# A change to a kernel

A Trainium2 kernel in raw Bass. Each change is traced through the code before it is run; then its result is given, and at the end why.

## The inputs

From the reference program:

~~~python
kernel_name = 'mk_gnn_ffn_d1_gnn_r8_481e9d'
~~~

The reference program's inputs, by name, type and shape:

~~~text
x: float32 [12500, 256]
src: int32 [200000]
dst: int32 [200000]
edge_weight: float32 [200000]
L0_gnn_W1: float32 [256, 256]
L0_gnn_b1: float32 [256]
L0_gnn_W2: float32 [256, 256]
L0_gnn_b2: float32 [256]
L0_ffn_W1: float32 [256, 1024]
L0_ffn_b1: float32 [1024]
L0_ffn_Wg: float32 [1024, 8]
L0_ffn_bg: float32 [8]
L0_ffn_Wd: float32 [8, 1024, 256]
L0_ffn_bd: float32 [8, 256]
~~~

## The kernel

This version passes the check below. Parts that the changes do not touch are left out, as marked.

~~~python
import concourse.bass as bass
from concourse import mybir
from contextlib import ExitStack
P = 128
def bass_gnn_then_routed_ffn(
    nc: bass.Bass,
    x: bass.AP,
    src: bass.AP,
    dst: bass.AP,
    edge_weight: bass.AP,
    gnn_W1: bass.AP,
    gnn_b1: bass.AP,
# ... lines 13 to 21 left out
):
    f32, i32, i16 = mybir.dt.float32, mybir.dt.int32, mybir.dt.int16
    ALU, ACT, AX = mybir.AluOpType, mybir.ActivationFunctionType, mybir.AxisListType
    N, C = x.shape
    E = dst.shape[0]
    HID = ffn_W1.shape[1]
    NX = ffn_Wg.shape[1]
    KC = C // P
    KH = HID // P
    T = 4
    GE = T * P
    W = 96
    SLOTS = 8
    HALF = SLOTS // 2
    ITERS = -(-E // (GE * SLOTS))
    NG = ITERS * SLOTS
    NH = NG // HALF
    NB = -(-N // P)
    LAST = N - (NB - 1) * P
    NPAD = NB * P
    LEAD = 3
    DEPTH = 5
    AGG = NPAD + W
    GCH = -(-NG // P)
    AHEAD = 4
    TBL = NG + AHEAD * HALF
    FULL_ROWS = E // GE
    LAST_EDGES = E - FULL_ROWS * GE
    BODY = (GCH - 1) * P
    TAILG = NG - BODY
    NT = NB + NX - 1
    QB = 4
    RING = 2 * QB
# ... lines 55 to 58 left out
    PG = P + NX
    PERB = 512 // PG
    FUSED = 2 * PERB
# ... lines 62 to 75 stand in the diff
    ctx = ExitStack()
    with ctx:
        def sb(name, shape, dt=f32):
            return ctx.enter_context(nc.sbuf_tensor(name, shape, dt))
        def ps(name, shape):
            return ctx.enter_context(nc.psum_tensor(name, shape, f32))
        def sem(name):
            return ctx.enter_context(nc.semaphore(name))
        aggT = sb("aggT", [P, KC, AGG])
        rows = sb("rows", [P, SLOTS, T, C])
        tdst = sb("tdst", [P, T, TBL])
        twgt = sb("twgt", [P, T, TBL])
        tsrc = sb("tsrc", [P, T, TBL], i16)
        idx = sb("idx", [P, AHEAD, HALF, T], i32)
        S = sb("S", [P, HALF, T, W])
        Sov = sb("Sov", [P, T, W])
# ... lines 92 to 98 left out
        identg = sb("identg", [P, KH, PG])
        b1col = sb("b1col", [P, KH])
        brow = sb("brow", [P, 2 * C + NX])
        zb = sb("zb", [P, C])
        ident = sb("ident", [P, P])
# ... lines 104 to 114 stand in the diff
        zexp = sb("zexp", [P, C])
        work = sb("work", [P, 16 * C])
        HT = work[:, 0:HID].rearrange("p (k n) -> p k n", k=KH)
        hid = work[:, HID:2 * HID].rearrange("p (k n) -> p k n", k=KH)
        payh = work[:, 2 * HID:3 * HID]
        w0 = 3 * HID
# ... lines 121 to 131 stand in the diff
        iota_w, tnum = iota_p[:, 0:W], iota_p[:, 0:NT]
        node = sb("node", [P, NB])
# ... lines 134 to 141 left out
        rdst_i, rsrc_i, rwgt, rdst, rsrc, rrel = table(0, i32), table(1, i32), table(2), table(3), table(4), table(5)
# ... lines 143 to 170 left out
        pB = ps("pB", [P, 1024])
        pC = ps("pC", [P, 1024])
        pOV = pZ[:, C:C + KC * W]
# ... lines 174 to 177 left out
        def group_sum(u):
            at = u % 2 * C
            return pA[:, u // 2, at:at + KC * W]
        block = ctx.enter_context(nc.Block())
        s_held = {e.engine: sem(f"held_{n}") for n, e in
                  (("sync", nc.sync), ("pool", nc.gpsimd), ("dve", nc.vector), ("act", nc.scalar))}
# ... lines 184 to 208 stand in the diff
        s_gath = [[sem(f"rows_gathered_{l}_{i}") for i in range(SLOTS)] for l in range(2)]
        s_S = [sem(f"S_ready_{l}") for l in range(2)]
        s_mm = [sem(f"group_multiplied_{l}") for l in range(2)]
        s_add = [sem(f"group_added_{l}") for l in range(2)]
        s_ovS = [sem(f"overflow_S_ready_{l}") for l in range(2)]
        s_ovmm = [sem(f"overflow_multiplied_{l}") for l in range(2)]
        s_ovadd = [sem(f"overflow_added_{l}") for l in range(2)]
# ... lines 216 to 224 left out
        s_h1st = sem("h1_stored")
# ... lines 226 to 264 left out
        def need(eng, semaphore, value):
            if isinstance(value, int) and value < 1:
                return
            eng.wait_ge(semaphore, value)
        def hold(eng, semaphore, value):
            if isinstance(value, int) and value < 1:
                return
            eng.wait_ge(semaphore, value)
            if not isinstance(value, int):
                eng.sem_inc(s_held[eng.engine], 1)
        class Steps:
            def __init__(self, eng, semaphore):
                self.eng, self.sem, self.base, self.n = eng, semaphore, 0, 0
            def then(self, ins, own=False):
                self.n += 1
                ins.then_inc(self.sem, 1)
                (hold if own else need)(self.eng, self.sem, self.base + self.n)
# ... lines 282 to 284 left out
        def runs(eng, count):
            yield 0
            with eng.Fori(1, count - 1) as i:
                yield i
            yield count - 1
# ... lines 290 to 293 left out
        def half_flags(eng, h):
            v = eng.value_load(regs[0:1, bass.ds(h, 1), 0], min_val=0, max_val=(1 << 17) - 1)
            return v >> 16, (v >> 8) & 255, v & 255
        def overflow_windows(eng, g):
            ws = eng.value_load(wins[0:1, bass.ds(g, 1), 0], min_val=0, max_val=NG * P)
            we = eng.value_load(wins[0:1, bass.ds(g, 1), 1], min_val=0, max_val=NG * P)
            return ws, we
        def ticks(eng, start, end, tick):
            with eng.If(start < end):
                with eng.Fori(start, end) as j:
                    tick(nc.s_assert_within(j, 0, NB - 1, skip_runtime_bounds_check_because=
# ... lines 305 to 346 stand in the diff
            for at, frm in ((0, gnn_b1), (C, gnn_b2), (2 * C, ffn_bg)):
                n = frm.shape[0]
# ... lines 349 to 352 left out
            sp.sem_inc(s_free[0], 1)
# ... lines 354 to 398 left out
        def _(pool):
# ... lines 400 to 407 left out
            pool.affine_select(out=flip[:, :], in_=ones[:, :], compare_op=ALU.is_equal, fill=0.0, base=-(P - 1),
                               pattern=[[1, P]], channel_multiplier=1).then_inc(s_const, 1)
            pool.affine_select(out=upto[:, :], in_=zeros[:, 0, :], compare_op=ALU.is_gt, fill=-1.0, base=0,
                               pattern=[[1, P]], channel_multiplier=-1).then_inc(s_const, 1)
            for t in (tdst, twgt, tsrc):
                pool.memset(t[:, :, NG:TBL], 0.0).then_inc(s_tbl_clear, 1)
            for to, pattern, base, per_lane in ((woff, [[W, KWIN + 1]], 0, 0),
                                                (prefer, [[-1, NX]], NX, 0), (iota_p, [[1, P]], 0, 0),
# ... lines 416 to 449 stand in the diff
                hold(pool, s_ids, t + 1)
                pool.indirect_dma_start(payx[:, q, :], None, pay_d,
                                        bass.IndirectOffsetOnAxis(ids[:, r:r + 1], 0)).then_inc(s_pg[q], 16)
            def scatter(t, q, r):
                hold(pool, s_o, t + 3)
                pool.indirect_dma_start(out, bass.IndirectOffsetOnAxis(ids[:, r:r + 1], 0), obuf[:, q, :],
                                        None, bounds_check=N - 1, oob_is_err=False).then_inc(s_out[q], 16)
# ... lines 457 to 466 left out
        def _(act):
            def copy_table(n):
                c = n % GCH
# ... lines 470 to 502 stand in the diff
                hold(act, s_z[layer], j + 1)
                act.activation(stage[:, :, :], aggT[:, :, block_of(j)],
                               ACT.Copy).then_inc(s_stage[layer], 1)
            def exponent(layer, j):
                act.wait_ge(s_zb[layer], j + 2)
                act.wait_ge(s_elu[layer], j + 1)
                act.activation(zneg[:, :], zb[:, :], ACT.Relu, scale=-1.0).then_inc(s_zneg[layer], 1)
                act.wait_ge(s_zneg[layer], j + 1)
                act.activation(zexp[:, :], zneg[:, :], ACT.Exp, scale=-1.0).then_inc(s_zexp[layer], 1)
            def tick1(j, h):
                if flows(0, j):
                    stage_block(0, j, h)
                exponent(0, j)
                if flows(0, j):
                    hold(act, s_stage[0], j + 2)
                    act.activation(aggT[:, :, block_of(j)], zeros[:, :, :], ACT.Copy).then_inc(s_blkclear, 1)
            def tick2(j, h):
# ... lines 520 to 531 left out
                act.activation(payh[:, FUSED * P:], pT[:, C:C + (KH - FUSED) * P], ACT.Copy).then_inc(s_payc, 1)
                if flows(4, j):
                    act.wait_ge(s_hb, j + 2)
                    act.wait_ge(s_log, j + 2)
# ... lines 536 to 544 stand in the diff
                        ticks(act, start, end, lambda j: (tick1, tick2)[layer](j, h))
                _, start, end = half_flags(act, NH)
# ... lines 547 to 553 left out
            GATE, NUM = per_node(4), per_node(12)
# ... lines 555 to 564 left out
            def copy_half(t, b2):
                act.wait_ge(s_eT, t + 1)
                act.wait_ge(s_y, t + 1)
                act.activation(HTx[:, b2, 0:KH // 2, :],
                               (pB, pC)[b2][:, 0:512].rearrange("p (k n) -> p k n", k=KH // 2),
                               ACT.Copy).then_inc(s_eTa, 1)
# ... lines 571 to 574 left out
        @block.vector
        def _(dve):
# ... lines 577 to 600 stand in the diff
                tc.then(v.tensor_scalar(Qi, Di, 5, None, ALU.arith_shift_right))
                tc.then(v.tensor_copy(Q, Qi))
                tc.then(v.tensor_scalar(D, Q, 21846.0, None, ALU.mult))
# ... lines 604 to 653 stand in the diff
            tc.then(v.tensor_copy(NVf[:, 0:NG], pROW[1]))
            tc.then(v.tensor_scalar(HIr[:, 0:NG], NVf[:, 0:NG], float(W), float(W - 1), ALU.mult, ALU.add))
# ... lines 656 to 669 left out
            tc.then(v.tensor_reduce(A[:, 0:NH], HIr[:, 0:NG].rearrange("o (h g) -> o h g", g=HALF),
                                    axis=AX.X, op=ALU.max))
# ... lines 672 to 674 left out
                A, B, d = B, A, 2 * d
            tc.then(v.tensor_copy(R[:, 0:NH], A[:, 1:NH + 1]))
# ... lines 677 to 682 stand in the diff
            tc.then(v.tensor_tensor(FL, INC4[:, :, HALF - 1], STA4[:, :, 0], ALU.subtract))
            tc.then(v.tensor_scalar(FL, FL, 1.0, 65536.0, ALU.min, ALU.mult))
            tc.then(v.memset(FLX[:, NH:NH + 1], 0.0))
            tc.then(v.tensor_tensor(FLX[:, 1:NH + 1], FLX[:, 1:NH + 1], A[:, 0:NH], ALU.add))
# ... lines 687 to 693 stand in the diff
            for sm in (s_zb[0], s_zb[1], s_xn2, s_hb, s_elu[0], s_elu[1], s_var2, s_xTc, s_lg):
                dve.sem_inc(sm, 1)
            dve.sem_inc(s_o, 2)
            dve.wait_ge(s_const, NCONST)
            dve.wait_ge(s_tcopied, 3 * GCH)
            dve.wait_ge(s_tbl_clear, 3)
            dve.wait_ge(s_regs, 1)
            dve.wait_ge(s_aggclear, 2)
            def build_S(layer, g, half):
                dve.wait_ge(s_mm[layer], g + (SLOTS - HALF + 1))
                for t in range(T):
                    last = v.tensor_scalar(S[:, half, t, :], iota_w[:, :], tdst[:, t, bass.ds(g, 1)],
                                           twgt[:, t, bass.ds(g, 1)], ALU.is_equal, ALU.mult)
                last.then_inc(s_S[layer], 1)
# ... lines 708 to 725 left out
            def bases_of(h, u):
                pair = dve.value_load(regs[0:1, bass.ds(h, 1), 1 + u // 2], min_val=0,
                                      max_val=(1 << 2 * PACK) - 1)
                return [nc.s_assert_within(one, 0, N - 1, skip_runtime_bounds_check_because=
                                           "a dst is below the number of nodes")
                        for one in (pair & ((1 << PACK) - 1), pair >> PACK)]
            def wide_groups(layer, h):
                hold(dve, s_add[layer], HALF * h + HALF)
                for u in range(0, HALF, 2):
# ... lines 735 to 751 stand in the diff
                dve.wait_ge(s_elu[layer], j + 1)
                v.tensor_tensor(zb[:, :], pZ[:, 0:C], brow[:, layer * C:(layer + 1) * C], ALU.add)\
                 .then_inc(s_zb[layer], 1)
            def elu(layer, j, to):
                dve.wait_ge(s_zexp[layer], j + 2)
                v.tensor_scalar(zexp[:, :], zexp[:, :], -1.0, None, ALU.add).then_inc(s_eln[layer], 1)
# ... lines 758 to 762 left out
            def tick1(j):
                z_biased(0, j)
                elu(0, j, hout).then_inc(s_elu[0], 1)
# ... lines 766 to 775 left out
            def tick2(j):
# ... lines 777 to 796 left out
                if flows(1, j):
# ... lines 798 to 800 left out
                    v.tensor_tensor(x1, zb[:, :], xb, ALU.add).then_inc(s_elu[1], 1)
                    dve.wait_ge(s_elu[1], j + 2)
                    bc.then(v.bn_stats(bstat[:, :], x1), own=True)
                    v.bn_aggr(bmv[:, :], bstat[:, :]).then_inc(s_var2, 1)
# ... lines 805 to 810 stand in the diff
                    for at in range(AHEAD):
                        stage_idx(layer, at, at)
                    tc.then(v.memset(pC[:, :], 0.0))
# ... lines 814 to 827 stand in the diff
                if layer == 0:
                    tick1(NB)
# ... lines 830 to 836 left out
            DL, EX, SC, OH, CNT, INC, PL = (gate(n) for n in range(7))
            MX, EM, SM, RS, GATE, SMX, VAL, AT, FARV, PLACE, TIL, LAN, NUM = (per_node(n) for n in range(13))
# ... lines 839 to 858 left out
            HB = NB // 2
# ... lines 860 to 939 left out
            dve.wait_ge(s_out[0], 16 * (NT // QB))
            output(NT - 1, 0)
        @block.tensor
        def _(pe):
            mm = nc.tensor.matmul
# ... lines 945 to 950 stand in the diff
                at = NG - c * P - cnt
                for to, vector in zip(pROW, (gvec(0), gvec(3))):
# ... lines 953 to 971 stand in the diff
            for sm in (s_xT, s_hT, s_z[0], s_z[1], s_log, s_hback):
                pe.sem_inc(sm, 1)
            pe.sem_inc(s_y, 2)
            def products(slot, Sx, to, semaphore):
                for k in range(KC):
                    for t in range(T):
                        last = mm(to[:, k * W:(k + 1) * W], rows[:, slot, t, k * P:(k + 1) * P], Sx[:, t, :],
                                  start=(t == 0), stop=(t == T - 1))
                last.then_inc(semaphore, 1)
# ... lines 981 to 987 left out
            def tick1(j):
                z_part(0, j)
            def tick2(j):
# ... lines 991 to 1007 left out
                if flows(3, j):
                    pe.wait_ge(s_hb, j + 2)
                    for m in range(KH):
                        for k in range(KC):
                            last = mm(pB[:, m * P:(m + 1) * P], w1[:, k, m * P:(m + 1) * P], xnT[:, k, :],
                                      start=(k == 0), stop=(k == KC - 1))
                    last.then_inc(s_hT, 1)
                if flows(0, j):
                    z_part(1, j)
                if flows(2, j):
                    pe.wait_ge(s_xn2, j + 2)
                    pe.wait_ge(s_payc, j + 2)
# ... lines 1020 to 1055 stand in the diff
            pe.wait_ge(s_payc, NB + DEPTH + 1)
            pe.wait_ge(s_hb, NB + 5)
            HB = NB // 2
            for to, what in ((pB, upto), (pC, ones)):
                for n in range(2):
                    last = mm(to[:, n * 512:n * 512 + HB * NX], what[:, :],
# ... lines 1062 to 1115 left out
~~~

## The check

Each version is built for the chip and then run in the instruction-level simulator with its race detector on. The run must end, and the outputs must be finite and agree with the reference within bounds. A version can fail by a data race, a semaphore race, a deadlock, NaN or inf, wrong values, a read of memory that it has not written, or a refusal by the build. The simulator fills memory that was never written with NaN and refuses most reads of bytes that still belong to an earlier tile.

## Change 1, to the kernel above

~~~diff
--- before.py
+++ after.py
@@ -62,14 +62,16 @@
     EPS = 1e-5
     PACK = 14
     KWIN = (N - 1) // W
-    LNC = NB // T
-    LNI = LNC // SLOTS
-    LNB = 4
-    LTAIL = NB - LNC * T
+    LNT = 7
+    LNR = LNT * P
+    LNC = NB // LNT
+    RAWI = LNC // 2
+    LNSHORT = LNC * LNR - N
     assert NH - 1 + LEAD >= NB
     assert SLOTS == 2 * HALF and HALF == 4 and NB < 256 and NPAD < (1 << PACK)
     assert NB % (2 * LB) == 0 and C + (KH - FUSED) * P <= 512 and 0 < TAILG <= 32 and FULL_ROWS > BODY
-    assert LNC == LNI * SLOTS and SLOTS % LNB == 0 and 3 * GCH <= LNC and LTAIL == 2 and NT % RING == 1 and NH < P
+    assert NB == LNC * LNT and LNC == 2 * RAWI and RAWI % 2 == 1 and LNC == 14 and NT % RING == 1 and NH < P
+    assert ITERS % 2 == 1 and ITERS > RAWI + 2
     xn_d = nc.dram_tensor("xn_scratch", [N, C], f32, kind="Internal").ap()
     h1_d = nc.dram_tensor("h1_scratch", [NPAD, C], f32, kind="Internal").ap()
     pay_d = nc.dram_tensor("pay_scratch", [NPAD, PAY], f32, kind="Internal").ap()
@@ -104,11 +106,6 @@
         flip = sb("flip", [P, P])
         ones = sb("ones", [P, P])
         upto = sb("upto", [P, P])
-        stats = sb("stats", [P, LNB, T, 6])
-        mv = sb("mv", [P, LNB, T, 2])
-        std = sb("std", [P, LNB, T])
-        rstd = sb("rstd", [P, LNB, T])
-        nmr = sb("nmr", [P, LNB, T])
         zeros = sb("zeros", [P, KC, P])
         stage = sb("stage", [P, KC, P])
         zneg = sb("zneg", [P, C])
@@ -121,11 +118,29 @@
         xnT = work[:, w0:w0 + C].rearrange("p (k n) -> p k n", k=KC)
         xn2, x1, xb = (work[:, w0 + C * n:w0 + C * (n + 1)] for n in (1, 2, 3))
         hout = payh[:, 0:C]
+        xc = [work[:, at:at + LNT * C].rearrange("p (t c) -> p t c", t=LNT) for at in (0, 2 * HID + C)]
+        assert LNT * C <= 2 * HID and 2 * HID + C + LNT * C <= 16 * C
         bstat = sb("bstat", [P, 6])
         bmv = sb("bmv", [P, 2])
         bstd = sb("bstd", [P, 2])
         lgpart = sb("lgpart", [P, 2, NX])
         LG = sb("LG", [P, NB + DEPTH + 1, NX])
+        lgflat = LG[:, :, :].rearrange("p b e -> p (b e)")
+        lg0 = 0
+        def of_logits(*shape):
+            nonlocal lg0
+            n = 1
+            for d in shape:
+                n *= d
+            lg0 += n
+            assert lg0 <= (NB + DEPTH + 1) * NX
+            return lgflat[:, lg0 - n:lg0]
+        stats = of_logits(SLOTS, T, 6).rearrange("p (s t k) -> p s t k", s=SLOTS, t=T)
+        mv = of_logits(SLOTS, T, 2).rearrange("p (s t k) -> p s t k", s=SLOTS, t=T)
+        std, rstd, nmr = (of_logits(SLOTS, T).rearrange("p (s t) -> p s t", s=SLOTS) for _ in range(3))
+        xstats = of_logits(LNT, 6).rearrange("p (t k) -> p t k", t=LNT)
+        xmv = of_logits(LNT, 2).rearrange("p (t k) -> p t k", t=LNT)
+        xstd, xrstd, xnmr = (of_logits(LNT) for _ in range(3))
         epsc = sb("epsc", [P, 1])
         prefer = sb("prefer", [P, NX])
         iota_p = sb("iota_p", [P, P])
@@ -184,25 +199,31 @@
         s_const = sem("constants_ready")
         NCONST = 10
         s_rows_clear = sem("edge_rows_padded")
-        s_rows = sem("edge_rows_loaded")
+        s_rows = [sem(f"edge_rows_loaded_{n}") for n in ("src", "dst", "weight")]
         s_w = sem("weights_loaded")
         s_tchain = sem("dve_table_step")
         s_float = sem("edge_rows_float")
+        s_rel = sem("edge_rows_relative")
         s_tT = sem("table_transposed")
         s_tcopied = sem("table_copied")
         s_gvec = sem("group_vectors_ready")
         s_grow = sem("group_rows_ready")
         s_regs = sem("register_table_ready")
         s_tbl_clear = sem("tables_cleared")
-        s_xin = [sem(f"x_loaded_{i}") for i in range(SLOTS)]
-        s_xst = [sem(f"xn_stored_{i}") for i in range(SLOTS)]
-        s_ln = sem("dve_layernorm_step")
-        s_var = sem("variance_ready")
-        s_std = sem("std_ready")
-        s_nmr = sem("layernorm_scales_ready")
-        s_nd = sem("normalised_by_dve")
-        s_na = sem("normalised_by_act")
-        s_np = sem("normalised_by_pool")
+        s_st = sem("row_statistics_taken")
+        s_var = sem("row_variance_ready")
+        s_std = sem("row_std_ready")
+        s_rstd = sem("row_rstd_ready")
+        s_nmr = sem("row_scales_ready")
+        s_na = sem("rows_normalised")
+        s_xin = sem("x_chunk_loaded")
+        s_xs = sem("x_chunk_statistics_taken")
+        s_xvar = sem("x_chunk_variance_ready")
+        s_xstd = sem("x_chunk_std_ready")
+        s_xrstd = sem("x_chunk_rstd_ready")
+        s_xnmr = sem("x_chunk_scales_ready")
+        s_xna = sem("x_chunk_normalised")
+        s_xst = sem("x_chunk_stored")
         s_aggclear = sem("aggT_cleared")
         s_blkclear = sem("aggT_block_cleared")
         s_idx = [sem(f"indices_staged_{l}") for l in range(2)]
@@ -305,42 +326,22 @@
                                             "the table's last end is the number of blocks"))
         @block.sync
         def _(sp):
-            def x_chunk(c):
-                return x[bass.ds(c * (T * P), T * P), :].rearrange("(p t) f -> p t f", t=T)
-            def xn_chunk(c):
-                return xn_d[bass.ds(c * (T * P), T * P), :].rearrange("(p t) f -> p t f", t=T)
-            XAHEAD = SLOTS - 2
-            for c in range(4):
-                sp.dma_start(rows[:, c, :, :], x_chunk(c)).then_inc(s_xin[c], 16)
+            tables = ((rsrc_i, src, s_rows[0]), (rdst_i, dst, s_rows[1]), (rwgt, edge_weight, s_rows[2]))
+            def body(to, frm, done):
+                sp.dma_start(to[:, 0:GCH - 1, :],
+                             frm[0:BODY * GE].rearrange("(c p e) -> p c e", p=P, e=GE)).then_inc(done, 16)
+            def tail(to, frm, done):
+                sp.dma_start(to[0:FULL_ROWS - BODY, GCH - 1, :],
+                             frm[BODY * GE:FULL_ROWS * GE].rearrange("(p e) -> p e", e=GE)).then_inc(done, 16)
+                sp.dma_start(to[FULL_ROWS - BODY:FULL_ROWS - BODY + 1, GCH - 1, 0:LAST_EDGES],
+                             frm[FULL_ROWS * GE:E].rearrange("(a e) -> a e", a=1)).then_inc(done, 16)
+            body(*tables[0])
+            body(*tables[1])
             sp.wait_ge(s_rows_clear, 3)
-            for to, frm in ((rdst_i, dst), (rsrc_i, src), (rwgt, edge_weight)):
-                sp.dma_start(to[:, 0:GCH - 1, :],
-                             frm[0:BODY * GE].rearrange("(c p e) -> p c e", p=P, e=GE)).then_inc(s_rows, 16)
-                sp.dma_start(to[0:FULL_ROWS - BODY, GCH - 1, :],
-                             frm[BODY * GE:FULL_ROWS * GE].rearrange("(p e) -> p e", e=GE)).then_inc(s_rows, 16)
-                sp.dma_start(to[FULL_ROWS - BODY:FULL_ROWS - BODY + 1, GCH - 1, 0:LAST_EDGES],
-                             frm[FULL_ROWS * GE:E].rearrange("(a e) -> a e", a=1)).then_inc(s_rows, 16)
-            for c in range(4, XAHEAD):
-                sp.dma_start(rows[:, c, :, :], x_chunk(c)).then_inc(s_xin[c], 16)
-            for i in runs(sp, LNI):
-                for s in range(SLOTS):
-                    c = SLOTS * i + s
-                    to = (s + XAHEAD) % SLOTS
-                    if not isinstance(i, int) or c + XAHEAD <= LNC:
-                        need(sp, s_xst[to], 16 * (i + 1 if s >= 2 else i))
-                        if isinstance(i, int) and c + XAHEAD == LNC:
-                            sp.dma_start(rows[:, to, 0, :], x[LNC * T * P:(NB - 1) * P, :]).then_inc(s_xin[to], 16)
-                            sp.dma_start(rows[0:LAST, to, 1, :], x[(NB - 1) * P:N, :]).then_inc(s_xin[to], 16)
-                        else:
-                            sp.dma_start(rows[:, to, :, :], x_chunk(c + XAHEAD)).then_inc(s_xin[to], 16)
-                    sp.wait_ge(s_nd, c + 1)
-                    sp.wait_ge(s_na, c + 1)
-                    sp.wait_ge(s_np, c + 1)
-                    sp.dma_start(xn_chunk(c), rows[:, s, :, :]).then_inc(s_xst[s], 16)
-            sp.wait_ge(s_nd, LNC + 1)
-            sp.wait_ge(s_na, LNC + 1)
-            sp.dma_start(xn_d[LNC * T * P:(NB - 1) * P, :], rows[:, 0, 0, :]).then_inc(s_xst[0], 16)
-            sp.dma_start(xn_d[(NB - 1) * P:N, :], rows[0:LAST, 0, 1, :]).then_inc(s_xst[0], 16)
+            tail(*tables[0])
+            tail(*tables[1])
+            body(*tables[2])
+            tail(*tables[2])
             for to, frm in ((wg1, gnn_W1), (wg2, gnn_W2), (w1, ffn_W1),
                             (identg[:, :, P:PG], ffn_Wg)):
                 sp.dma_start(to[:, :, :], frm.rearrange("(k p) n -> p k n", p=P)).then_inc(s_w, 16)
@@ -416,34 +417,36 @@
                                                 (node, [[P, NB]], 0, 1)):
                 pool.iota(to[:, :], pattern, base=base, channel_multiplier=per_lane,
                           allow_small_or_imprecise_dtypes=True).then_inc(s_const, 1)
-            for i in runs(pool, LNI):
-                for s in range(SLOTS):
-                    c = SLOTS * i + s
-                    hold(pool, s_nmr, c + 1)
-                    pool.tensor_scalar(rows[:, s, T - 1, :], rows[:, s, T - 1, :], mv[:, s % LNB, T - 1, 0:1],
-                                       rstd[:, s % LNB, T - 1:T], ALU.subtract, ALU.mult).then_inc(s_np, 1)
-            for layer, source in ((0, xn_d), (1, h1_d)):
-                if layer == 0:
-                    pool.wait_ge(s_xst[0], 16 * (LNI + 2))
-                    for s in range(1, SLOTS):
-                        pool.wait_ge(s_xst[s], 16 * LNI)
-                else:
-                    pool.wait_ge(s_h1st, 16 * NB)
-                def iteration(i, par):
-                    for s in range(SLOTS):
-                        g = SLOTS * i + s
-                        if s % HALF == 0:
-                            hold(pool, s_idx[layer], 2 * i + s // HALF + 1)
-                        hold(pool, s_mm[layer], g + 1)
-                        for t in range(T):
-                            at = idx[:, 2 * par + s // HALF, s % HALF, t:t + 1]
-                            pool.indirect_dma_start(rows[:, s, t, :], None, source,
-                                                    bass.IndirectOffsetOnAxis(at, 0))\
-                                .then_inc(s_gath[layer][s], 16)
-                with pool.Fori(0, ITERS // 2) as q:
-                    for par in range(2):
-                        iteration(2 * q + par, par)
-                iteration(ITERS - 1, (ITERS - 1) % 2)
+            def gathers(layer, source, i, par, half):
+                for u in range(HALF):
+                    s = half * HALF + u
+                    if u == 0:
+                        hold(pool, s_idx[layer], 2 * i + half + 1)
+                    hold(pool, s_mm[layer], SLOTS * i + s + 1)
+                    for t in range(T):
+                        at = idx[:, 2 * par + half, u, t:t + 1]
+                        pool.indirect_dma_start(rows[:, s, t, :], None, source,
+                                                bass.IndirectOffsetOnAxis(at, 0))\
+                            .then_inc(s_gath[layer][s], 16)
+            def iteration(layer, source, i, par):
+                for half in range(2):
+                    gathers(layer, source, i, par, half)
+            with pool.Fori(0, RAWI // 2) as q:
+                for par in range(2):
+                    iteration(0, x, 2 * q + par, par)
+            iteration(0, x, RAWI - 1, (RAWI - 1) % 2)
+            gathers(0, x, RAWI, RAWI % 2, 0)
+            pool.wait_ge(s_xst, 16 * LNC + 1)
+            gathers(0, xn_d, RAWI, RAWI % 2, 1)
+            with pool.Fori((RAWI + 1) // 2, ITERS // 2) as q:
+                for par in range(2):
+                    iteration(0, xn_d, 2 * q + par, par)
+            iteration(0, xn_d, ITERS - 1, (ITERS - 1) % 2)
+            pool.wait_ge(s_h1st, 16 * NB)
+            with pool.Fori(0, ITERS // 2) as q:
+                for par in range(2):
+                    iteration(1, h1_d, 2 * q + par, par)
+            iteration(1, h1_d, ITERS - 1, (ITERS - 1) % 2)
             pool.wait_ge(s_payst, 16 * NB)
             pool.wait_ge(s_x1st, 16 * NB)
             def gather(t, q, r):
@@ -470,33 +473,15 @@
                 cnt = P if c < GCH - 1 else TAILG
                 act.wait_ge(s_tT, n + 1)
                 at = NG - c * P - cnt
-                act.activation((tdst, tsrc, twgt)[n // GCH][:, :, at:at + cnt],
+                act.activation((tsrc, tdst, twgt)[n // GCH][:, :, at:at + cnt],
                                pB[:, (n % 2) * 512:(n % 2 + 1) * 512].rearrange("p (t g) -> p t g", t=T)[:, :, 0:cnt],
                                ACT.Copy).then_inc(s_tcopied, 1)
-            def root(c, par, n):
-                act.wait_ge(s_var, c + 1)
-                act.activation(std[:, par, 0:n], mv[:, par, 0:n, 1], ACT.Sqrt, bias=epsc[:, :]).then_inc(s_std, 1)
-            def normalise(c, slot, par, n):
-                act.wait_ge(s_nmr, c + 1)
-                for t in range(1, max(n - 1, 2)):
-                    last = act.activation(rows[:, slot, t, :], rows[:, slot, t, :], ACT.Identity,
-                                          bias=nmr[:, par, t:t + 1], scale=rstd[:, par, t:t + 1])
-                last.then_inc(s_na, 1)
-            for i in runs(act, LNI):
-                for s in range(SLOTS):
-                    c = SLOTS * i + s
-                    root(c, s % LNB, T)
-                    if isinstance(c, int) and c >= LNC - 3 * GCH:
-                        copy_table(c - (LNC - 3 * GCH))
-                    if not (isinstance(c, int) and c == 0):
-                        normalise(c - 1, (s - 1) % SLOTS, (s - 1) % LNB, T)
-            root(LNC, 0, LTAIL)
-            normalise(LNC - 1, SLOTS - 1, LNB - 1, T)
-            normalise(LNC, 0, 0, LTAIL)
-            act.wait_ge(s_tcopied, 3 * GCH)
+            for n in range(3 * GCH):
+                copy_table(n)
             act.wait_ge(s_const, NCONST)
             act.wait_ge(s_grow, 1)
-            act.activation(aggT[:, 1, :], zeros[:, 0, 0:1].to_broadcast([P, AGG]), ACT.Copy).then_inc(s_aggclear, 1)
+            act.wait_ge(s_tcopied, 3 * GCH)
+            act.activation(aggT[:, 0, :], zeros[:, 0, 0:1].to_broadcast([P, AGG]), ACT.Copy).then_inc(s_aggclear, 1)
             act.wait_ge(s_regs, 1)
             def stage_block(layer, j, h):
                 act.wait_ge(s_add[layer], HALF * h + HALF)
@@ -536,9 +521,60 @@
                     act.activation(HT, hid, ACT.Gelu).then_inc(s_gelu, 1)
             for sm in (s_stage[0], s_zexp[0], s_stage[1], s_zexp[1], s_std2, s_gelu, s_payc):
                 act.sem_inc(sm, 1)
+            def chunk_rows(c):
+                at = c * LNR - ((c + 3) >> 4) * LNSHORT - ((c + 2) >> 4) * LNR
+                return bass.ds(at if isinstance(c, int) else nc.s_assert_within(
+                    at, 0, N - LNR, skip_runtime_bounds_check_because="the last chunk ends at the last row"), LNR)
+            def load_chunk(c, buf):
+                act.dma_start(xc[buf], x[chunk_rows(c), :].rearrange("(p t) f -> p t f", t=LNT)).then_inc(s_xin, 16)
+            def row_root(pair, s):
+                act.wait_ge(s_var, pair + 1)
+                act.activation(std[:, s:s + 2, :], mv[:, s:s + 2, :, 1], ACT.Sqrt, bias=epsc[:, :]).then_inc(s_std, 1)
+            def row_normalise(pair, s):
+                act.wait_ge(s_nmr, pair + 1)
+                for n in range(2):
+                    for t in range(T):
+                        last = act.activation(rows[:, s + n, t, :], rows[:, s + n, t, :], ACT.Identity,
+                                              bias=nmr[:, s + n, t:t + 1], scale=rstd[:, s + n, t:t + 1])
+                    last.then_inc(s_na, 1)
+            def chunk_root(c):
+                act.wait_ge(s_xvar, c + 1)
+                act.activation(xstd[:, :], xmv[:, :, 1], ACT.Sqrt, bias=epsc[:, :]).then_inc(s_xstd, 1)
+            def chunk_normalise(c, buf):
+                act.wait_ge(s_xnmr, c + 1)
+                for t in range(LNT):
+                    last = act.activation(xc[buf][:, t, :], xc[buf][:, t, :], ACT.Identity,
+                                          bias=xnmr[:, t:t + 1], scale=xrstd[:, t:t + 1])
+                last.then_inc(s_xna, 1)
+            def chunk_store(c, buf):
+                hold(act, s_xna, c + 1)
+                hold(act, s_xst, 16 * c + 1)
+                act.dma_start(xn_d[chunk_rows(c), :].rearrange("(p t) f -> p t f", t=LNT), xc[buf])\
+                   .then_inc(s_xst, 16)
+            load_chunk(0, 0)
+            act.sem_inc(s_xst, 1)
+            for pair in range(HALF // 2):
+                row_root(pair, 2 * pair)
+            for pair in range(HALF // 2):
+                row_normalise(pair, 2 * pair)
+            with act.Fori(0, RAWI) as i:
+                for half in range(2):
+                    h = 2 * i + half
+                    _, start, end = half_flags(act, h)
+                    ticks(act, start, end, lambda j: tick1(j, h))
+                    ahead = (1 - half) * HALF
+                    row_root(2 * h + 2, ahead)
+                    row_normalise(2 * h + 2, ahead)
+                    chunk_root(h)
+                    row_root(2 * h + 3, ahead + 2)
+                    row_normalise(2 * h + 3, ahead + 2)
+                    chunk_normalise(h, half)
+                    chunk_store(h, half)
+                    load_chunk(h + 1, 1 - half)
+            act.wait_ge(s_xin, 16 * (LNC + 1))
             act.preload_act_table(ACT.Exp)
             for layer in range(2):
-                with act.Fori(0, ITERS) as i:
+                with act.Fori(0 if layer else RAWI, ITERS) as i:
                     for half in range(2):
                         h = 2 * i + half
                         _, start, end = half_flags(act, h)
@@ -577,24 +613,34 @@
             v = nc.vector
             tc = Steps(dve, s_tchain)
             tc.then(v.memset(epsc[:, :], EPS))
-            dve.wait_ge(s_const, 4)
-            v.tensor_copy(identg[:, :, 0:P], ident[:, :].unsqueeze(1).to_broadcast([P, KH, P])).then_inc(s_const, 1)
+            v.memset(aggT[:, 1, :], 0.0).then_inc(s_aggclear, 1)
+            def stage_idx(layer, h, at):
+                to = idx[:, bass.ds(at, 1), :, :].rearrange("p a g t -> p (a g) t")
+                v.tensor_copy(to, tsrc[:, :, bass.ds(h * HALF, HALF)].rearrange("p t g -> p g t"))\
+                 .then_inc(s_idx[layer], 1)
             def tables():
-                dve.wait_ge(s_rows, 9 * 16)
                 parts = ((P, slice(0, GCH - 1)), (TAILG, slice(GCH - 1, GCH)))
+                dve.wait_ge(s_rows[0], 3 * 16)
                 for n, c in parts:
                     v.tensor_copy(rsrc[0:n, c, :], rsrc_i[0:n, c, :]).then_inc(s_float, 1)
+                dve.wait_ge(s_rows[1], 3 * 16)
+                for n, c in parts:
                     tc.then(v.tensor_copy(rdst[0:n, c, :], rdst_i[0:n, c, :]))
                 LO, HI, D, Q = gvec(0), gvec(1), gvec(2), gvec(3)
                 Di, Qi, NVi = gvec(5, i32), gvec(6, i32), gvec(7, i32)
                 tc.then(v.memset(flat[:, 6 * RW:6 * RW + 2 * GCH], 0.0))
                 for n, c in parts:
-                    v.tensor_reduce(LO[0:n, c], rdst[0:n, c, :], axis=AX.X, op=ALU.min)
-                    tc.then(v.tensor_reduce(HI[0:n, c], rdst[0:n, c, :], axis=AX.X, op=ALU.max))
+                    tc.then(v.tensor_reduce(LO[0:n, c], rdst[0:n, c, :], axis=AX.X, op=ALU.min))
+                dve.wait_ge(s_tcopied, GCH)
+                dve.wait_ge(s_tbl_clear, 3)
+                for at in range(AHEAD):
+                    stage_idx(0, at, at)
                 for c in range(GCH):
                     n = P if c < GCH - 1 else TAILG
                     v.tensor_scalar(rrel[0:n, c, :], rdst[0:n, c, :], LO[0:n, c:c + 1], None, ALU.subtract)\
-                     .then_inc(s_float, 1)
+                     .then_inc(s_rel, 1)
+                for n, c in parts:
+                    tc.then(v.tensor_reduce(HI[0:n, c], rdst[0:n, c, :], axis=AX.X, op=ALU.max))
                 assert W == 96
                 tc.then(v.tensor_tensor(D, HI, LO, ALU.subtract))
                 tc.then(v.tensor_copy(Di, D))
@@ -604,50 +650,9 @@
                 tc.then(v.tensor_copy(Di, D))
                 tc.then(v.tensor_scalar(NVi, Di, 16, None, ALU.arith_shift_right))
                 v.tensor_copy(Q, NVi).then_inc(s_gvec, 1)
-            lnc = Steps(dve, s_ln)
-            def statistics(c, slot, par, n):
-                for t in range(n):
-                    last = v.bn_stats(stats[:, par, t, :], rows[:, slot, t, :])
-                lnc.then(last, own=True)
-                for t in range(n):
-                    last = v.bn_aggr(mv[:, par, t, :], stats[:, par, t, :])
-                last.then_inc(s_var, 1)
-            def scales(c, slot, par, n):
-                dve.wait_ge(s_std, c + 1)
-                lnc.then(v.reciprocal(rstd[:, par, 0:n], std[:, par, 0:n]))
-                v.scalar_tensor_tensor(out=nmr[:, par, 0:n], in0=mv[:, par, 0:n, 0], scalar=-1.0,
-                                       in1=rstd[:, par, 0:n], op0=ALU.mult, op1=ALU.mult).then_inc(s_nmr, 1)
-                v.tensor_scalar(rows[:, slot, 0, :], rows[:, slot, 0, :], mv[:, par, 0, 0:1], rstd[:, par, 0:1],
-                                ALU.subtract, ALU.mult).then_inc(s_nd, 1)
-            for i in runs(dve, LNI):
-                if isinstance(i, int) and i == 1:
-                    tables()
-                first_chunk = isinstance(i, int) and i == 0
-                lnc.base, lnc.n = 0 if first_chunk else 2 * SLOTS * i - 1, 0
-                for s in range(SLOTS):
-                    c = SLOTS * i + s
-                    dve.wait_ge(s_xin[s], 16 * (i + 1))
-                    need(dve, s_na, c - (LNB - 1))
-                    need(dve, s_np, c - (LNB - 1))
-                    statistics(c, s, s % LNB, T)
-                    if s or not first_chunk:
-                        scales(c - 1, (s - 1) % SLOTS, (s - 1) % LNB, T)
-            lnc.base, lnc.n = 2 * LNC - 1, 0
-            dve.wait_ge(s_xin[0], 16 * (LNI + 2))
-            dve.wait_ge(s_na, LNC - (LNB - 1))
-            dve.wait_ge(s_np, LNC - (LNB - 1))
-            statistics(LNC, 0, 0, LTAIL)
-            scales(LNC - 1, SLOTS - 1, LNB - 1, T)
-            scales(LNC, 0, 0, LTAIL)
-            def stage_idx(layer, h, at):
-                to = idx[:, bass.ds(at, 1), :, :].rearrange("p a g t -> p (a g) t")
-                v.tensor_copy(to, tsrc[:, :, bass.ds(h * HALF, HALF)].rearrange("p t g -> p g t"))\
-                 .then_inc(s_idx[layer], 1)
-            dve.wait_ge(s_tcopied, 3 * GCH)
-            for at in range(AHEAD):
-                stage_idx(0, at, at)
-            dve.wait_ge(s_grow, 1)
-            v.memset(aggT[:, 0, :], 0.0).then_inc(s_aggclear, 1)
+            tables()
+            dve.wait_ge(s_const, 4)
+            v.tensor_copy(identg[:, :, 0:P], ident[:, :].unsqueeze(1).to_broadcast([P, KH, P])).then_inc(s_const, 1)
             dve.wait_ge(s_grow, 1)
             LOr, HIr, NVf, INC, STA = grow(1, i32), grow(0), grow(2), grow(3), grow(4)
             tc.then(v.tensor_copy(LOr[:, 0:NG], pROW[0]))
@@ -677,6 +682,7 @@
             tc.then(v.tensor_scalar(R[:, 0:NH], R[:, 0:NH], 7, None, ALU.arith_shift_right))
             tc.then(v.tensor_copy(A[:, 0:NH], R[:, 0:NH]))
             tc.then(v.tensor_scalar(A[:, 0:NH], A[:, 0:NH], -1.0, float(NB - 1), ALU.mult, ALU.add))
+            dve.wait_ge(s_const, NCONST)
             tc.then(v.tensor_scalar(B[:, 0:NH], tnum[0:1, 0:NH], float(LEAD), None, ALU.add))
             tc.then(v.tensor_tensor(A[:, 0:NH], A[:, 0:NH], B[:, 0:NH], ALU.min))
             INC4, STA4 = (a[:, 0:NG].rearrange("o (h g) -> o h g", g=HALF) for a in (INC, STA))
@@ -687,7 +693,7 @@
             tc.then(v.scalar_tensor_tensor(out=FLX[:, 2:NH + 1], in0=A[:, 0:NH - 1], scalar=256.0,
                                            in1=FLX[:, 2:NH + 1], op0=ALU.mult, op1=ALU.add))
             tc.then(v.tensor_copy(regs[0:1, :, 0], FLX))
-            tc.then(v.memset(work[:, :], 0.0))
+            tc.then(v.memset(work[:, LNT * C:2 * HID + C], 0.0))
             tc.then(v.memset(pZ[:, :], 0.0))
             tc.then(v.memset(pT[:, 0:C], 0.0))
             v.memset(bmv[:, :], 1.0).then_inc(s_regs, 1)
@@ -735,17 +741,48 @@
                     bases = bases_of(h, u)
                     for n in range(2):
                         overflow(layer, HALF * h + u + n, bases[n])
-            def edges_half(layer, h):
-                for u in range(0, HALF, 2):
-                    g = HALF * h + u
-                    bases = bases_of(h, u)
-                    dve.wait_ge(s_mm[layer], g + 2 + SLOTS)
-                    for n in range(2):
-                        hold(dve, s_add[layer], g + n + HALF)
-                        to = aggT[:, :, bass.ds(bases[n], W)]
-                        v.tensor_tensor(to, to, group_sum(u + n).rearrange("p (k n) -> p k n", k=KC), ALU.add)\
-                         .then_inc(s_add[layer], 1)
-                        build_S(layer, g + n + HALF, u + n)
+            def edges_pair(layer, h, u):
+                g = HALF * h + u
+                bases = bases_of(h, u)
+                dve.wait_ge(s_mm[layer], g + 2 + SLOTS)
+                for n in range(2):
+                    hold(dve, s_add[layer], g + n + HALF)
+                    to = aggT[:, :, bass.ds(bases[n], W)]
+                    v.tensor_tensor(to, to, group_sum(u + n).rearrange("p (k n) -> p k n", k=KC), ALU.add)\
+                     .then_inc(s_add[layer], 1)
+                    build_S(layer, g + n + HALF, u + n)
+            def row_statistics(pair, s, value):
+                for n in range(2):
+                    dve.wait_ge(s_gath[0][s + n], value)
+                    for t in range(T):
+                        last = v.bn_stats(stats[:, s + n, t, :], rows[:, s + n, t, :])
+                last.then_inc(s_st, 1)
+                hold(dve, s_st, pair + 1)
+                for n in range(2):
+                    for t in range(T):
+                        last = v.bn_aggr(mv[:, s + n, t, :], stats[:, s + n, t, :])
+                last.then_inc(s_var, 1)
+            def row_scales(pair, s):
+                dve.wait_ge(s_std, pair + 1)
+                v.reciprocal(rstd[:, s:s + 2, :], std[:, s:s + 2, :]).then_inc(s_rstd, 1)
+                dve.wait_ge(s_rstd, pair + 1)
+                v.scalar_tensor_tensor(out=nmr[:, s:s + 2, :], in0=mv[:, s:s + 2, :, 0], scalar=-1.0,
+                                       in1=rstd[:, s:s + 2, :], op0=ALU.mult, op1=ALU.mult).then_inc(s_nmr, 1)
+            def chunk_statistics(c, buf):
+                dve.wait_ge(s_xin, 16 * (c + 1))
+                for t in range(LNT):
+                    last = v.bn_stats(xstats[:, t, :], xc[buf][:, t, :])
+                last.then_inc(s_xs, 1)
+                hold(dve, s_xs, c + 1)
+                for t in range(LNT):
+                    last = v.bn_aggr(xmv[:, t, :], xstats[:, t, :])
+                last.then_inc(s_xvar, 1)
+            def chunk_scales(c):
+                dve.wait_ge(s_xstd, c + 1)
+                v.reciprocal(xrstd[:, :], xstd[:, :]).then_inc(s_xrstd, 1)
+                dve.wait_ge(s_xrstd, c + 1)
+                v.scalar_tensor_tensor(out=xnmr[:, :], in0=xmv[:, :, 0], scalar=-1.0, in1=xrstd[:, :],
+                                       op0=ALU.mult, op1=ALU.mult).then_inc(s_xnmr, 1)
             def z_biased(layer, j):
                 dve.wait_ge(s_z[layer], j + 1)
                 dve.wait_ge(s_zexp[layer], j + 1)
@@ -805,6 +842,7 @@
             for layer in range(2):
                 if layer:
                     dve.wait_ge(s_blkclear, NB)
+                    dve.wait_ge(s_xin, 16 * (LNC + 1))
                     dve.wait_ge(s_w, 8 * 16)
                     for s in range(SLOTS):
                         dve.wait_ge(s_gath[0][s], 16 * T * ITERS)
@@ -814,14 +852,37 @@
                 dve.sem_inc(s_add[layer], HALF)
                 for u in range(HALF):
                     build_S(layer, u, u)
-                with dve.Fori(0, ITERS) as i:
+                if layer == 0:
+                    for pair in range(HALF // 2):
+                        row_statistics(pair, 2 * pair, 16 * T)
+                    for pair in range(HALF // 2):
+                        row_scales(pair, 2 * pair)
+                    with dve.Fori(0, RAWI) as i:
+                        for half in range(2):
+                            h = 2 * i + half
+                            ahead, value = (1 - half) * HALF, (i + half + 1) * (16 * T)
+                            ovf, start, end = half_flags(dve, h)
+                            with dve.If(ovf > 0):
+                                wide_groups(0, h)
+                            row_statistics(2 * h + 2, ahead, value)
+                            ticks(dve, start, end, tick1)
+                            edges_pair(0, h, 0)
+                            row_scales(2 * h + 2, ahead)
+                            chunk_statistics(h, half)
+                            row_statistics(2 * h + 3, ahead + 2, value)
+                            edges_pair(0, h, 2)
+                            chunk_scales(h)
+                            row_scales(2 * h + 3, ahead + 2)
+                            stage_idx(0, h + AHEAD, (i & 1) * 2 + half)
+                with dve.Fori(0 if layer else RAWI, ITERS) as i:
                     for half in range(2):
                         h = 2 * i + half
                         ovf, start, end = half_flags(dve, h)
                         with dve.If(ovf > 0):
                             wide_groups(layer, h)
                         ticks(dve, start, end, (tick1, tick2)[layer])
-                        edges_half(layer, h)
+                        for u in range(0, HALF, 2):
+                            edges_pair(layer, h, u)
                         stage_idx(layer, h + AHEAD, (i & 1) * 2 + half)
                 _, start, end = half_flags(dve, NH)
                 ticks(dve, start, end, (tick1, tick2)[layer])
@@ -945,6 +1006,20 @@
             for layer in range(2):
                 pe.sem_inc(s_mm[layer], SLOTS)
             pe.wait_ge(s_const, 4)
+            def transposed(n, rowtable, c):
+                cnt = P if c < GCH - 1 else TAILG
+                need(pe, s_tcopied, n - 1)
+                for t in range(T):
+                    at = (n % 2) * 512 + t * P
+                    last = mm(pB[:, at:at + cnt], rowtable[0:cnt, c, t * P:(t + 1) * P],
+                              flip[0:cnt, P - cnt:P], start=True, stop=True)
+                last.then_inc(s_tT, 1)
+            pe.wait_ge(s_float, 2)
+            for c in range(GCH):
+                transposed(c, rsrc, c)
+            for c in range(GCH):
+                pe.wait_ge(s_rel, c + 1)
+                transposed(GCH + c, rrel, c)
             pe.wait_ge(s_gvec, 1)
             for c in range(GCH):
                 cnt = P if c < GCH - 1 else TAILG
@@ -953,19 +1028,9 @@
                     last = mm(to[:, at:at + cnt], vector[0:cnt, c:c + 1], flip[0:cnt, P - cnt:P],
                               start=True, stop=True)
             last.then_inc(s_grow, 1)
-            pe.wait_ge(s_float, 2 + GCH)
-            pe.wait_ge(s_rows, 9 * 16)
-            n = 0
-            for rowtable in (rrel, rsrc, rwgt):
-                for c in range(GCH):
-                    cnt = P if c < GCH - 1 else TAILG
-                    need(pe, s_tcopied, n - 1)
-                    for t in range(T):
-                        at = (n % 2) * 512 + t * P
-                        last = mm(pB[:, at:at + cnt], rowtable[0:cnt, c, t * P:(t + 1) * P],
-                                  flip[0:cnt, P - cnt:P], start=True, stop=True)
-                    last.then_inc(s_tT, 1)
-                    n += 1
+            pe.wait_ge(s_rows[2], 3 * 16)
+            for c in range(GCH):
+                transposed(2 * GCH + c, rwgt, c)
             pe.wait_ge(s_tcopied, 3 * GCH)
             pe.wait_ge(s_regs, 1)
             pe.wait_ge(s_const, NCONST)
@@ -1020,36 +1085,42 @@
                     for k in range(KC):
                         last = nc.tensor.transpose(pT[:, k * P:(k + 1) * P], xn2[:, k * P:(k + 1) * P], ident[:, :])
                     last.then_inc(s_xT, 1)
-            def wide_groups(layer, i, h, half):
+            def rows_ready(layer, i, h, u, half, raw):
+                if raw:
+                    pe.wait_ge(s_na, HALF * h + u + 1)
+                else:
+                    pe.wait_ge(s_gath[layer][half * HALF + u], 16 * T * (i + 1))
+            def half_of(layer, i, half, raw, tick):
+                h = 2 * i + half
+                ovf, start, end = half_flags(pe, h)
+                with pe.If(ovf > 0):
+                    for u in range(HALF):
+                        ws, we = overflow_windows(pe, HALF * h + u)
+                        with pe.If(ws < we):
+                            with pe.Fori(ws, we) as w:
+                                rows_ready(layer, i, h, u, half, raw)
+                                pe.wait_ge(s_ovS[layer], w + 1)
+                                products(half * HALF + u, Sov, pOV, s_ovmm[layer])
+                            pe.wait_ge(s_ovadd[layer], we)
                 for u in range(HALF):
-                    s = half * HALF + u
-                    ws, we = overflow_windows(pe, HALF * h + u)
-                    with pe.If(ws < we):
-                        with pe.Fori(ws, we) as w:
-                            pe.wait_ge(s_gath[layer][s], 16 * T * (i + 1))
-                            pe.wait_ge(s_ovS[layer], w + 1)
-                            products(s, Sov, pOV, s_ovmm[layer])
-                        pe.wait_ge(s_ovadd[layer], we)
-            def edges_half(layer, i, h, half):
-                for u in range(HALF):
-                    s, g = half * HALF + u, HALF * h + u
-                    pe.wait_ge(s_gath[layer][s], 16 * T * (i + 1))
+                    g = HALF * h + u
+                    rows_ready(layer, i, h, u, half, raw)
                     pe.wait_ge(s_S[layer], g + 1)
                     if u % 2 == 0:
                         pe.wait_ge(s_add[layer], g + 2)
-                    products(s, S[:, u, :, :], group_sum(u), s_mm[layer])
+                    products(half * HALF + u, S[:, u, :, :], group_sum(u), s_mm[layer])
+                ticks(pe, start, end, tick)
             pe.wait_ge(s_w, 8 * 16)
-            for layer in range(2):
-                with pe.Fori(0, ITERS) as i:
+            with pe.Fori(0, RAWI) as i:
+                for half in range(2):
+                    half_of(0, i, half, True, tick1)
+            pe.wait_ge(s_na, HALF * (LNC + 1))
+            for layer, tick in ((0, tick1), (1, tick2)):
+                with pe.Fori(0 if layer else RAWI, ITERS) as i:
                     for half in range(2):
-                        h = 2 * i + half
-                        ovf, start, end = half_flags(pe, h)
-                        with pe.If(ovf > 0):
-                            wide_groups(layer, i, h, half)
-                        edges_half(layer, i, h, half)
-                        ticks(pe, start, end, (tick1, tick2)[layer])
+                        half_of(layer, i, half, False, tick)
                 _, start, end = half_flags(pe, NH)
-                ticks(pe, start, end, (tick1, tick2)[layer])
+                ticks(pe, start, end, tick)
             for j in range(NB, NB + DEPTH):
                 tick2(j)
             pe.wait_ge(s_oh, 1)
~~~

### Trace

1. Hunks in diff order.
   - Constants: LNT=7, LNR=896, LNC=NB/7, RAWI=LNC/2, LNSHORT, new asserts.
   - Layernorm scratch tensors removed. Statistics become slices of `LG`; `xc` becomes two windows of `work`.
   - Semaphores: `s_rows` split in three; `s_rel`, `s_st`..`s_na` and `s_x*` added.
   - sync: layernorm traffic gone; edge-table DMAs reordered.
   - pool: normalising gone; raw gathers from `x`, then `xn_d`, then `h1_d`.
   - act: table order (tsrc, tdst, twgt); `aggT[:,0]` cleared here; new raw loop with chunk loads and stores.
   - dve: `aggT[:,1]` cleared first, `tables()` reordered, `identg` copy moved later, an NCONST wait added, `work` memset narrowed, raw loop added.
   - pe: rsrc, rrel, then row vectors, then rwgt; raw loop gated by `s_na`.

2. Sizes. LNC == 14 gives NB=98, NPAD=12544, RAWI=7, LNSHORT=12544-N. KC=2 is taken from the two `aggT` clears, so C=256. `work` is 4096 columns; xb ending at 3*HID+4C bounds HID by 1024. With HID=1024, `xc[0]` is 0:1792, `xc[1]` is 2304:4096, and `hout` is 2048:2304, between them. The memset covers 1792:2304, and the chunk DMAs write the rest on all 128 partitions, so no column stays unwritten.

3. `LG` space. stats 8*4*6=192, mv 64, three of 32=96, xstats 42, xmv 14, three of 7=21: 429 columns of 104*NX. NX of 5 or more suffices, and the code asserts it. The input list gives `L0_ffn_Wg` as [1024, 8], so NX is 8.

4. Chunk addresses. c=0: 0. c=12: 15>>4=0, so 12*896. c=13: 16>>4=1, so 13*896-LNSHORT=N-896. c=14: 17>>4=1 and 16>>4=1, so again N-896. Chunks 12 and 13 overlap in xn_d, but `hold(act, s_xst, 16 * c + 1)` makes store 13 wait for all of store 12.

5. Does load h+1 overwrite a buffer still being stored? It targets buffer 1-half, which held chunk h-1. `chunk_store(h)` waits 16h+1, meaning stores 0..h-1 plus the initial 1, before the load is issued. For h=0 the wait is 1, met by `act.sem_inc(s_xst, 1)` with no DMA yet issued. Loads never overlap on `s_xin`: load h+1 follows `s_xnmr`, hence dve's wait for load h. Partial DMA increments cannot satisfy a wait early.

6. Row pairs by hand. The prelude does pairs 0,1 on slots 0..3 at value 64. i=0, half 0: pairs 2,3, slots 4..7, value 64. i=0, half 1: slots 0..3, value 128. i=6, half 1 (h=13): groups 56..59, slots 0..3, value 8*64, the raw half of iteration 7. `s_na` rises once per group: 8+13*4=60=HALF*(LNC+1), pe's wait. Groups 60..63 come from xn_d after `s_xst` reaches 16*14+1=225.

7. Can the pool wait at 225 deadlock? Store 13 is in act's h=13 trip, which needs groups only to 59. Those are gathered before the wait. In trip h, dve's `row_statistics` needs the multiplications of half h-1, already done, and act runs its ticks before waiting on `s_var` and `s_nmr`. dve ticks wait on act and pe; pe multiplies half h from `s_na` values act gave in trip h-1 and then ticks. `row_scales(2h+3)` follows chunk_scales; act issues chunk_root and row_root before the matching normalise. The cycle does not close.

8. Statistics hazards. The Trainium skill's VectorE page says its drain does not make a same-engine read-after-write safe. Each such step has a wait: `s_st` before bn_aggr, `s_rstd` before the product, `s_xs` and `s_xrstd` for chunks. Does dve overwrite xnmr while act reads it? The next writes follow `s_xstd`, which act issues after `hold(act, s_xna, c + 1)`. Row scales return to a slot only after s_na, pe's multiply, a new gather and dve's gather wait.

9. In-place normalising. bn_stats finishes before s_var and s_nmr, then act writes, then pe reads after `s_na`. Pool regathers only after `s_mm`. A single increment on the last of four activations rests on ScalarE's strict FIFO.

10. Tables. PE's n=0..3 is rsrc, 4..7 rrel, 8..11 rwgt; act's tuple matches. dve waits `s_tcopied` at GCH=4 before stage_idx, which pe and act reach from `s_float` 2 alone. LO is step-waited before rrel; pe waits `s_rel` c+1. Row vectors follow `s_gvec`; the same banks alternate under `need(pe, s_tcopied, n - 1)`. Pool gathers only after `s_idx`.

11. Does the early clear of `aggT[:,1]` hit the edge tables? `flat`'s placement is left out. The asserts give GCH=4, six tables of 2048 plus eight vectors of 4: 12320 columns. One `aggT` plane is 12640, so they fit in plane 0, which act clears after `s_grow` and all 12 table copies.

12. Bodies are now loaded before `s_rows_clear`. If the clear touched whole tables this would race. The clear's lines are left out; tails, the only partly filled chunk, still wait for it. No printed line shows an overlap.

13. Removed ordering: dve once waited `s_np`, behind the iotas. `tnum` now has the added `s_const` NCONST wait; the identg increment comes earlier on dve, so it is reachable. PE's wait of 4 cannot be met by that increment, since dve itself waits 4 first.

14. Second layer reuse. dve waits `s_xin` 16*15 and all layer-0 gathers; the xn_d gathers follow every store, so `work` and `LG` are free. Act waits the last load as well. Stale `work` contents are finite x values in place of zeros.

15. The riskiest accesses are the `xc` windows aliased to layer-2 scratch, closed by `act.wait_ge(s_xin, 16 * (LNC + 1))`, dve's equal wait and the gather waits. The remaining risk is the pad clear and table placement in left-out lines. The forecast is a pass.

Verdict before the run: it passes the check (chance of passing: 75 in 100).

### Result

The version passed the check. It also gave the right result on a Trainium2 chip.

## Why change 1 passed

A near version failed with a data race:

~~~text
RaceCondition: Single-core race (core 0)
READ(iota_p) without proper synchronization with prior op WRITE(iota_p) which is Pool instruction #19, but this READ is only synchronized with Pool instructions through #16.
Prior Instruction I-249 :  PL Iota out=[dt.float32@iota_p_set:[[128, 128], [1, 128]]] pattern=[[1, 128]] base=0 channel_multiplier=0  update:S[constants_ready]++1
[cut]
~~~

From that version to this one:

~~~diff
--- before.py
+++ after.py
@@ -572,4 +572,5 @@
                     chunk_store(h, half)
                     load_chunk(h + 1, 1 - half)
+            act.wait_ge(s_xin, 16 * (LNC + 1))
             act.preload_act_table(ACT.Exp)
             for layer in range(2):
@@ -682,4 +683,5 @@
             tc.then(v.tensor_copy(A[:, 0:NH], R[:, 0:NH]))
             tc.then(v.tensor_scalar(A[:, 0:NH], A[:, 0:NH], -1.0, float(NB - 1), ALU.mult, ALU.add))
+            dve.wait_ge(s_const, NCONST)
             tc.then(v.tensor_scalar(B[:, 0:NH], tnum[0:1, 0:NH], float(LEAD), None, ALU.add))
             tc.then(v.tensor_tensor(A[:, 0:NH], A[:, 0:NH], B[:, 0:NH], ALU.min))
@@ -841,4 +843,5 @@
                 if layer:
                     dve.wait_ge(s_blkclear, NB)
+                    dve.wait_ge(s_xin, 16 * (LNC + 1))
                     dve.wait_ge(s_w, 8 * 16)
                     for s in range(SLOTS):
~~~

The easiest place to break was VectorE's read of `tnum`, a view of `iota_p`. The old kernel ordered it through `dve.wait_ge(s_np, LNC - (LNB - 1))`: Pool's normalising work was issued behind the iotas. This change deletes that work and its waits. In `tables()` what remains on Pool is `dve.wait_ge(s_tbl_clear, 3)`, and those three memsets stand just before the iotas.

The message fits exactly: synchronized with Pool instructions only "through #16", the last memset, while the list `woff`, `prefer`, `iota_p` puts the `iota_p` write at #19. The near version lacked `dve.wait_ge(s_const, NCONST)` before `B` is built from `tnum`; the later NCONST wait on that queue comes too late. The full count of 10 includes VectorE's own `identg` increment, which is issued earlier, so the wait can be met.

The rule is the message's, and the skill overview agrees: engines run independently and need a semaphore between them.

The other two added lines, `wait_ge(s_xin, 16 * (LNC + 1))` on act and dve, cover chunk 14, loaded into `xc[0]` and otherwise awaited by no printed line before layer 2 reuses `work`. A race without them is likely; not run separately.

The trace in hindsight. The forecast was right. Step 13 decided it: it saw the lost `s_np` ordering and the added NCONST wait, though step 15 ranked the `xc` windows as riskier.

Step 10 is false in "from s_float 2 alone": PE also passes `pe.wait_ge(s_const, 4)` first, harmlessly. Step 14 is false in "finite x values": only `xc[0]` ends with raw chunk 14; `xc[1]` holds chunk 13 normalised in place, also finite. Step 12 is too broad in "Bodies are now loaded before `s_rows_clear`": only the src and dst bodies are, while the weight body follows the wait. In step 5, "no DMA yet issued" holds for stores only, since `load_chunk(0, 0)` stands one line above the increment.

The counts 429, 60, 225, 12320 and 12640 recount correctly. Steps 11 and 12 rested on left-out lines, the placement of `flat` and the pad clear. The simulator pass settles those doubts for the check; the chip gave the right result in its own run.

To carry over. When a change deletes an engine's work, list what its completion semaphore also ordered, such as constants written earlier on that queue, and check that each consumer still waits, before its first read, for an increment on that write or on a later compute instruction or drain of that queue.
